# A change to a kernel

A Trainium2 kernel in Tile. Each change is traced through the code before it is run; then its result is given, and at the end why.

## The inputs

From the reference program:

~~~python
kernel_name = 'mk_seq_preln_d2_jaxref_r8_b7c2e4'
~~~

The reference program's inputs, by name, type and shape:

~~~text
L0_attn_x: float32 [8, 1024, 128]
L0_attn_Wq: float32 [256, 128]
L0_attn_Wkv_down: float32 [64, 128]
L0_attn_Wk_up: float32 [256, 64]
L0_attn_Wv_up: float32 [256, 64]
L0_attn_Wo: float32 [128, 256]
L0_ffn_gate_w: float32 [14, 128]
L0_ffn_w1: float32 [14, 128, 256]
L0_ffn_b1: float32 [14, 256]
L0_ffn_w2: float32 [14, 256, 128]
L0_ffn_b2: float32 [14, 128]
L1_attn_Wq: float32 [128, 128]
L1_attn_Wk: float32 [128, 128]
L1_attn_Wv: float32 [128, 128]
L1_attn_Wo: float32 [128, 128]
L1_ffn_router_w: float32 [8, 128]
L1_ffn_W1: float32 [8, 128, 512]
L1_ffn_b1: float32 [8, 512]
L1_ffn_W2: float32 [8, 512, 128]
L1_ffn_b2: float32 [8, 128]
~~~

## The kernel

This version passes the check below. Parts that the changes do not touch are left out, as marked.

~~~python
from contextlib import ExitStack
import concourse.bass as bass
import concourse.tile as tile
from concourse import mybir
# ... lines 5 to 10 stand in the diff
PSUM = bass.MemoryType.PSUM
P = 128
NB = 8
T = 1024
D = 128
CPB = T // P
NCHUNK = NB * CPB
LN_EPS = 1e-5
HD0 = 32
SCALE0 = HD0 ** -0.5
# ... lines 21 to 26 stand in the diff
E1, F1 = 8, 512
K1 = F1 // P
CAP1 = 1280
STEPS1 = 29
NOT_AN_EXPERT = 1000.0
BLK = 512
# ... lines 33 to 44 stand in the diff
    keep = ctx.enter_context(tc.tile_pool(name="keep", bufs=1))
    stat = ctx.enter_context(tc.tile_pool(name="stat", bufs=2))
    xs = []
    for b in range(NB):
        xb = keep.tile([P, CPB, D], F32, name=f"x{b}", tag=f"x{b}")
        xs.append(xb)
    nc.sync.dma_start(out=xs[0], in_=x[0].rearrange("(c p) d -> p c d", p=P))
    cst = keep.tile([P, C_END], F32, name="cst")
    nc.scalar.dma_start(out=cst, in_=consts)
    ident = cst[:, C_ID:C_ID + P]
    causal = cst[:, C_CAUS:C_CAUS + P]
    below = cst[:, C_LOW:C_LOW + P]
    blockdiag = cst[:, C_BD:C_BD + H1 * VW]
    headmask = cst[:, C_HM:C_HM + 4]
    scanmask = cst[:, C_SCAN:C_SCAN + NCHUNK]
    ones = keep.tile([P, P], F32, name="ones")
# ... lines 61 to 67 stand in the diff
        st = stat.tile([P, CPB, 6], F32, name="bnst")
        for c in range(CPB):
            nc.vector.bn_stats(st[:, c, :], xs[b][:, c, :])
            nc.vector.bn_aggr(mvs[b][:, c, :], st[:, c, :])
        ve = stat.tile([P, CPB], F32, name="ve")
        nc.vector.tensor_scalar(ve, mvs[b][:, :, 1], LN_EPS, None, ALU.add)
        nc.gpsimd.tensor_tensor(rstds[b], ve, mhalf, ALU.pow)
    def ln_apply(dst, b, c):
        nc.vector.tensor_scalar(
            dst, xs[b][:, c, :], mvs[b][:, c, 0:1], rstds[b][:, c:c + 1], ALU.subtract, ALU.mult
        )
    def ln_pieces(b, work, psum, ptag):
        xn = []
        def first():
            ln_stats(b)
            xn.append(work.tile([P, CPB, D], F32, name="xn"))
        def half(h):
            tp = psum.tile([P, CPK, P], F32, name="tp", tag=ptag)
            for i in range(CPK):
                c = h * CPK + i
                ln_apply(xn[0][:, c, :], b, c)
                nc.tensor.transpose(tp[:, i, :], xn[0][:, c, :], ident)
            nc.vector.tensor_copy(xT[b][:, h * BLK:(h + 1) * BLK], tp.rearrange("p c t -> p (c t)"))
        return [first, lambda: half(0), lambda: half(1)]
    def probabilities(b, w_sb, ne, psum, ptag):
        lg = psum.tile([P, CPB, ne], F32, name="lg", tag=ptag)
        for c in range(CPB):
            nc.tensor.matmul(
                lg[:, c, :], lhsT=xT[b][:, c * P:(c + 1) * P], rhs=w_sb, start=True, stop=True
            )
        shape = [P, CPB, ne]
        mx = stat.tile([P, CPB], F32, name="mx")
        nc.vector.tensor_reduce(mx, lg, AX.X, ALU.max)
        pr = stat.tile(shape, F32, name="pr", tag=f"pr{ne}")
        nc.vector.tensor_tensor(pr, lg, mx.unsqueeze(2).to_broadcast(shape), ALU.subtract)
        nc.scalar.activation(pr, pr, AF.Exp)
        sm = stat.tile([P, CPB], F32, name="sm")
        nc.vector.tensor_reduce(sm, pr, AX.X, ALU.add)
# ... lines 106 to 112 stand in the diff
        cand = stat.tile(shape, F32, name="cand", tag=f"cand{ne}")
        nc.vector.tensor_tensor(cand, pr, pm.unsqueeze(2).to_broadcast(shape), ALU.is_equal)
# ... lines 115 to 130 stand in the diff
        wkd_sb = wts.tile([P, R0], F32, name="wkd_sb")
        nc.scalar.dma_start(out=wkd_sb, in_=wkd)
        wku_sb = wts.tile([R0, 2 * P], F32, name="wku_sb")
        nc.scalar.dma_start(out=wku_sb, in_=wku)
        wq_sb = wts.tile([P, 2 * P], F32, name="wq_sb")
        nc.scalar.dma_start(out=wq_sb, in_=wq)
        wvu_sb = wts.tile([R0, 8 * HD0], F32, name="wvu_sb")
        nc.scalar.dma_start(out=wvu_sb, in_=wvu)
        wo0_sb = wts.tile([P, 2, D], F32, name="wo0_sb")
        nc.scalar.dma_start(out=wo0_sb, in_=wo0.rearrange("(g p) d -> p g d", p=P))
        gate_sb = wts.tile([P, E0], F32, name="gate_sb")
        nc.scalar.dma_start(out=gate_sb, in_=gate)
        ones_h = wts.tile([P, P], BF16, name="ones_h")
# ... lines 144 to 157 stand in the diff
                        xn[0][:, c, :], xs[b][:, c, :], mvs[b][:, c, 0:1], rstds[b][:, c:c + 1],
                        ALU.subtract, ALU.mult,
                    )
            def half(h):
                tp = bank((P, CPK, P), "tp")
                for i in range(CPK):
                    nc.tensor.transpose(tp[:, i, :], xn[0][:, h * CPK + i, :], ident)
                nc.scalar.copy(xT[b][:, h * BLK:(h + 1) * BLK], tp.rearrange("p c t -> p (c t)"))
            return [first, lambda: half(0), lambda: half(1)]
        def prep_batch(b):
            kvls[b] = kvl = work.tile([R0, T], F32, name="kvl")
            vs[b] = v = work.tile([P, CPB, 8 * HD0], F32, name="v")
            outs[b] = work.tile([P, 2, T], F32, name="outT")
            def latent(h):
                ps = bank(name="lat")
                cols = slice(h * BLK, (h + 1) * BLK)
                nc.tensor.matmul(ps[:R0, :], lhsT=wkd_sb, rhs=xT[b][:, cols], start=True, stop=True)
                nc.scalar.copy(kvl[:, cols], ps[:R0, :])
            def values(c2):
                ps = bank((P, 2, 8 * HD0), "val")
                for i in range(2):
                    c = 2 * c2 + i
                    nc.tensor.matmul(
                        ps[:, i, :], lhsT=kvl[:, c * P:(c + 1) * P], rhs=wvu_sb, start=True, stop=True
# ... lines 182 to 188 stand in the diff
        def prep_group(n):
# ... lines 190 to 205 stand in the diff
                r = slice(32 * h, 32 * h + 32)
                ps = bank(name="big")
                nc.tensor.matmul(
                    ps, lhsT=qTs[n][r, qc * P:(qc + 1) * P], rhs=kTs[n][r, kb * BLK:(kb + 1) * BLK],
                    start=True, stop=True,
# ... lines 211 to 222 stand in the diff
            nc.vector.tensor_tensor(parts[2], rest, parts[1], ALU.subtract)
            for i in range(3):
                for h in range(4):
                    row = 32 * h + i
                    nc.sync.dma_start(
                        out=nbs[n][row:row + 1, qb * BLK:(qb + 1) * BLK].rearrange("o (c t) -> o c t", c=CPK),
                        in_=parts[i][CPK * h:CPK * (h + 1), :],
                    )
        def scores(n, qb, kc, hp, e):
            cols = slice(qb * BLK, (qb + 1) * BLK)
            for h in (2 * hp, 2 * hp + 1):
                r = slice(32 * h, 32 * h + 32)
                r3 = slice(32 * h, 32 * h + 3)
                st = bank(name="st")
                nc.tensor.matmul(st, lhsT=ones_h[r3, :], rhs=nbs[n][r3, cols], start=True, stop=False)
                nc.tensor.matmul(
                    st, lhsT=kTs[n][r, kc * P:(kc + 1) * P], rhs=qTs[n][r, cols], start=False, stop=True
# ... lines 240 to 242 left out
        def weigh(n, qb, kc, e, den):
            b, g = divmod(n, 2)
            key = (n, qb, den)
            if kc == 0:
                vds[key] = pvd.tile([P, BLK], F32, name="den" if den else "num")
            for h in range(4):
                c0 = (4 * g + h) * HD0
                nc.tensor.matmul(
                    vds[key][32 * h:32 * h + 32, :],
                    lhsT=ones[:, :HD0] if den else vs[b][:, kc, c0:c0 + HD0], rhs=e[:, h, :],
                    start=kc == 0, stop=kc == CPB - 1,
                )
            if kc == CPB - 1:
                s = work.tile([P, BLK], F32, name="dens" if den else "nums")
                nc.scalar.copy(s, vds.pop(key))
                if den:
                    top = tops.pop()
                    def divide(i):
                        cols = slice(i * 64, (i + 1) * 64)
                        nc.vector.reciprocal(s[:, cols], s[:, cols])
                        nc.gpsimd.tensor_tensor(
                            outs[b][:, g, qb * BLK + i * 64:qb * BLK + (i + 1) * 64], top[:, cols], s[:, cols],
                            ALU.mult,
                        )
                    return [lambda i=i: divide(i) for i in range(BLK // 64)]
                tops.append(s)
            return []
        def finish_batch(b):
            def project(h):
                ps = bank((P, CPK, D), "op")
                for i in range(CPK):
                    c = h * CPK + i
                    for g in range(2):
                        nc.tensor.matmul(
                            ps[:, i, :], lhsT=outs[b][:, g, c * P:(c + 1) * P], rhs=wo0_sb[:, g, :],
                            start=g == 0, stop=g == 1,
# ... lines 279 to 302 stand in the diff
            qc, kb, hp = u // 4, (u // 2) % 2, u % 2
            largest(n, qc, kb, 1 - hp)
        for piece in prep_batch(0) + prep_group(0):
            piece()
        more = prep_group(1)
        for u in range(len(HALF)):
            smax_step(0, u)
            if u % 16 == 15:
# ... lines 311 to 314 left out
        for n in range(NG):
            b, g = divmod(n, 2)
            pieces = []
            if g == 0 and b + 1 < NB:
# ... lines 319 to 323 left out
            if n + 2 < NG:
                pieces.append(None)
            done, queue = 0, []
            for p in pieces:
                queue += prep_group(n + 2) if p is None else list(p)
            for u, (qb, kc, hp) in enumerate(HALF):
                if hp == 0:
                    e = work.tile([P, 4, BLK], F32, name="e", bufs=3)
# ... lines 332 to 336 left out
                if weighing is not None:
                    dividing += weigh(*weighing, den=hp == 1)
                if dividing:
                    dividing.pop(0)()
                if hp == 1:
                    weighing = (n, qb, kc, e)
                upto = (u + 1) * len(queue) // len(HALF)
                for piece in queue[done:upto]:
                    piece()
                done = upto
        weigh(*weighing, den=False)
        for piece in weigh(*weighing, den=True):
            piece()
# ... lines 350 to 424 stand in the diff
    w1_sb, w2_sb = [], []
    for e in range(E1):
        t = late.tile([P, F1], F32, name=f"W1_{e}", tag=f"W1_{e}")
        nc.sync.dma_start(out=t, in_=w1b[e])
        w1_sb.append(t)
        t = late.tile([P, K1, D], F32, name=f"W2_{e}", tag=f"W2_{e}")
        nc.sync.dma_start(out=t, in_=w2b[e].rearrange("(k p) d -> p k d", p=P))
        w2_sb.append(t)
    b1_sb = late.tile([P, E1, K1], F32, name="B1_sb")
    nc.scalar.dma_start(out=b1_sb, in_=b1b)
    b2_sb = late.tile([E1, D], F32, name="B2_sb")
    nc.scalar.dma_start(out=b2_sb, in_=b2b)
    b2_0 = late.tile([P, D], F32, name="B2_0")
    nc.scalar.dma_start(out=b2_0, in_=b2b[0:1, :].to_broadcast([P, D]))
    with ExitStack() as ph:
        wts = ph.enter_context(tc.tile_pool(name="c_w", bufs=1))
        work = ph.enter_context(tc.tile_pool(name="c_work", bufs=2))
        pa = ph.enter_context(tc.tile_pool(name="c_pa", bufs=4, space=PSUM))
        po = ph.enter_context(tc.tile_pool(name="c_po", bufs=2, space=PSUM))
        pm = ph.enter_context(tc.tile_pool(name="c_pm", bufs=2, space=PSUM))
        wq_sb = wts.tile([P, D], F32, name="wq1_sb")
        nc.scalar.dma_start(out=wq_sb, in_=wq1)
        wkv_sb = wts.tile([P, 2 * D], F32, name="wkv1_sb")
        nc.scalar.dma_start(out=wkv_sb, in_=wkv1)
        wo_sb = wts.tile([P, D], F32, name="wo1_sb")
        nc.scalar.dma_start(out=wo_sb, in_=wo1)
        router_sb = wts.tile([P, E1], F32, name="router_sb")
        nc.scalar.dma_start(out=router_sb, in_=router)
        def linear_attention(b):
            for piece in ln_pieces(b, work, pm, "pm"):
                piece()
            qT = work.tile([P, T], F32, name="qT1")
            kT = work.tile([P, T], F32, name="kT1")
            for h in range(2):
                cols = slice(h * BLK, (h + 1) * BLK)
                for dst, w in ((qT, wq_sb), (kT, wkv_sb[:, :D])):
                    ps = pm.tile([P, BLK], F32, name="ps", tag="pm")
                    nc.tensor.matmul(ps, lhsT=w, rhs=xT[b][:, cols], start=True, stop=True)
                    nc.vector.tensor_scalar(dst[:, cols], ps, 0.0, FEPS, ALU.max, ALU.add)
            qm = work.tile([P, 4, T], F32, name="qm", bufs=1)
            for j in range(4):
                nc.vector.tensor_scalar(qm[:, j, :], qT, headmask[:, j:j + 1], None, ALU.mult)
            state = work.tile([P, H1 * VW], F32, name="state", bufs=3)
            nc.gpsimd.memset(state, 0.0)
            for h in range(2):
                att = work.tile([P, CPK, D], F32, name="att")
                for i in range(CPK):
                    c = h * CPK + i
                    cols = slice(c * P, (c + 1) * P)
                    ps = pm.tile([P, 2 * D], F32, name="ps", tag="pm")
                    nc.tensor.matmul(ps, lhsT=xT[b][:, cols], rhs=wkv_sb, start=True, stop=True)
                    kk = work.tile([P, D], F32, name="kk")
                    nc.vector.tensor_scalar(kk, ps[:, :D], 0.0, FEPS, ALU.max, ALU.add)
                    va = work.tile([P, H1, VW], F32, name="va")
                    nc.gpsimd.memset(va[:, :, HD1:VW], 1.0)
                    nc.scalar.copy(
                        va[:, :, :HD1], ps[:, D:].rearrange("p (h m) -> p h m", h=H1)
                    )
                    am = work.tile([P, H1, P], F32, name="am")
                    for g in range(4):
                        r = slice(32 * g, 32 * g + 32)
                        a = pa.tile([P, 4, P], F32, name="a")
                        nc.tensor.matmul(a, lhsT=kT[r, cols], rhs=qm[r, :, cols], start=True, stop=True)
                        nc.vector.tensor_tensor(
                            am[:, 4 * g:4 * g + 4, :], a,
                            causal.unsqueeze(1).to_broadcast([P, 4, P]), ALU.mult,
                        )
                    o = po.tile([P, H1, VW], F32, name="o")
                    nc.tensor.matmul(
                        o.rearrange("p h m -> p (h m)"), lhsT=qT[:, cols], rhs=state,
# ... lines 495 to 501 left out
                    if c < CPB - 1:
                        ps = pm.tile([P, H1 * VW], F32, name="ps", tag="pm")
# ... lines 504 to 506 left out
                        add = work.tile([P, H1 * VW], F32, name="add")
                        nc.vector.tensor_tensor(add, ps, blockdiag, ALU.mult)
                        after = work.tile([P, H1 * VW], F32, name="state", bufs=3)
                        nc.gpsimd.tensor_tensor(after, state, add, ALU.add)
                        state = after
                    z = work.tile([P, H1], F32, name="z")
                    nc.vector.tensor_scalar(z, o[:, :, HD1], FEPS, None, ALU.add)
                    nc.vector.reciprocal(z, z)
                    nc.vector.tensor_tensor(
                        att[:, i, :].rearrange("p (h m) -> p h m", h=H1), o[:, :, :HD1],
                        z.unsqueeze(2).to_broadcast([P, H1, HD1]), ALU.mult,
                    )
# ... lines 519 to 525 stand in the diff
                    nc.tensor.matmul(py[:, i, :], lhsT=attT[:, i, :], rhs=wo_sb, start=True, stop=True)
                xv = xs[b][:, h * CPK:(h + 1) * CPK, :]
                nc.vector.tensor_tensor(xv, py, xv, ALU.add)
        def route(b):
            for piece in ln_pieces(b, work, pm, "pm"):
                piece()
            pr = probabilities(b, router_sb, E1, pm, "pm")
            top = first_of_largest(pr, E1, cst[:, C_I8:C_I8 + E1], ohs[b])
            nc.vector.tensor_tensor(
# ... lines 535 to 541 stand in the diff
        route(NB - 1)
    with ExitStack() as ph:
        res = ph.enter_context(tc.tile_pool(name="d_res", bufs=1))
        work = ph.enter_context(tc.tile_pool(name="d_work", bufs=2))
        ph_ps = ph.enter_context(tc.tile_pool(name="d_ph", bufs=4, space=PSUM))
        py_ps = ph.enter_context(tc.tile_pool(name="d_py", bufs=2, space=PSUM))
        pc_ps = ph.enter_context(tc.tile_pool(name="d_pc", bufs=2, space=PSUM))
        ys = [res.tile([P, CPK, D], F32, name=f"y{i}", tag=f"y{i}") for i in range(NBLK)]
        y0s = [res.tile([P, CPK, D], F32, name=f"y0{i}", tag=f"y0{i}") for i in range(NBLK)]
        def hidden1(blk, e):
            b, h = divmod(blk, 2)
            g = work.tile([P, K1, BLK], F32, name="h")
            for k in range(K1):
                ps = ph_ps.tile([P, BLK], F32, name="ph")
                nc.tensor.matmul(
                    ps, lhsT=w1_sb[e][:, k * P:(k + 1) * P],
                    rhs=xT[b][:, h * BLK:(h + 1) * BLK], start=True, stop=True,
                )
                if k % 2:
                    nc.vector.tensor_scalar(g[:, k, :], ps, b1_sb[:, e, k:k + 1], 0.0, ALU.add, ALU.max)
                else:
                    nc.scalar.activation(g[:, k, :], ps, AF.Relu, bias=b1_sb[:, e, k:k + 1])
            return g
        def output1(blk, e, g):
            b, h = divmod(blk, 2)
            y = ys[blk]
            if e == 0:
# ... lines 569 to 575 stand in the diff
                    nc.tensor.matmul(pb[:, i, :], lhsT=ohT[:, i, :], rhs=b2_sb, start=True, stop=True)
                nc.scalar.copy(y, pb)
            py = py_ps.tile([P, CPK, D], F32, name="py")
            for i in range(CPK):
                for k in range(K1):
                    nc.tensor.matmul(
                        py[:, i, :], lhsT=g[:, k, i * P:(i + 1) * P], rhs=w2_sb[e][:, k, :],
                        start=k == 0, stop=k == K1 - 1,
                    )
            if e == 0:
                nc.vector.tensor_tensor(
                    y0s[blk], py, b2_0.unsqueeze(1).to_broadcast([P, CPK, D]), ALU.add
                )
            for i in range(CPK):
                nc.vector.scalar_tensor_tensor(
                    y[:, i, :], py[:, i, :], ohs[b][:, h * CPK + i, e:e + 1], y[:, i, :],
                    ALU.mult, ALU.add,
                )
        full = [P, E1, NCHUNK]
        thr = res.tile([P, E1], F32, name="thr")
        nc.vector.memset(thr, 0.0)
        cmp = res.tile(full, F32, name="cmp")
        def wide(t):
            return t.unsqueeze(2).to_broadcast(full)
        def count(t):
            n = work.tile([P, E1], F32, name="n")
            nc.vector.tensor_reduce(n, t, AX.X, ALU.add)
            ps = pc_ps.tile([P, E1], F32, name="pc", tag="pc")
            nc.tensor.matmul(ps, lhsT=ones, rhs=n, start=True, stop=True)
            return ps
        def narrow(i):
            bit = 0.5 ** i
            cand = work.tile([P, E1], F32, name="candidate")
            nc.vector.tensor_scalar(cand, thr, bit, None, ALU.add)
            nc.vector.tensor_tensor(cmp, pv, wide(cand), ALU.is_ge)
            n = count(cmp)
            up = work.tile([P, E1], F32, name="up")
            nc.vector.tensor_scalar(up, n, float(CAP1), bit, ALU.is_ge, ALU.mult)
            nc.vector.tensor_tensor(thr, thr, up, ALU.add)
        kept = res.tile([P, NCHUNK], F32, name="kept")
        drop = res.tile([P, NCHUNK], F32, name="drop")
        def decide():
# ... lines 618 to 621 left out
            at = res.tile(full, F32, name="at")
            nc.vector.tensor_tensor(at, pv, wide(thr), ALU.is_equal)
            flat = "p e c -> p (e c)"
            before = pc_ps.tile(full, F32, name="pc", tag="pc")
            nc.tensor.matmul(before.rearrange(flat), lhsT=below, rhs=at.rearrange(flat), start=True, stop=True)
            total = pc_ps.tile(full, F32, name="pc", tag="pc")
# ... lines 628 to 638 left out
            nc.vector.tensor_scalar(cmp, pv, 0.0, None, ALU.is_gt)
            nc.vector.tensor_tensor(above, above, cmp, ALU.mult)
            nc.vector.tensor_reduce(kept, above.rearrange("p e c -> p c e"), AX.X, ALU.add)
            nc.vector.tensor_scalar(drop, kept, -1.0, 1.0, ALU.mult, ALU.add)
        last = None
        n = 0
        for blk in range(NBLK):
            for e in range(E1):
                g = hidden1(blk, e)
                if last is not None:
                    output1(*last)
                last = (blk, e, g)
# ... lines 651 to 656 left out
        output1(*last)
        for blk in range(NBLK):
            b, h = divmod(blk, 2)
            for i in range(CPK):
                c = h * CPK + i
                xv = xs[b][:, c, :]
                cc = b * CPB + c
                nc.vector.scalar_tensor_tensor(
                    xv, ys[blk][:, i, :], kept[:, cc:cc + 1], xv, ALU.mult, ALU.add
                )
                nc.vector.scalar_tensor_tensor(
                    xv, y0s[blk][:, i, :], drop[:, cc:cc + 1], xv, ALU.mult, ALU.add
                )
            nc.sync.dma_start(
                out=out[b, h * BLK:(h + 1) * BLK, :].rearrange("(c p) d -> p c d", p=P),
                in_=xs[b][:, h * CPK:(h + 1) * CPK, :],
            )
def _constants(np):
    c = np.zeros((P, C_END), np.float32)
    p = np.arange(P)
    c[:, C_ID:C_ID + P] = np.eye(P)
    c[:, C_CAUS:C_CAUS + P] = p[None, :] >= p[:, None]
    c[:, C_LOW:C_LOW + P] = p[:, None] < p[None, :]
    c[:, C_BD:C_BD + H1 * VW] = np.repeat(p[:, None] // HD1 == np.arange(H1)[None, :], VW, axis=1)
    c[:, C_HM:C_HM + 4] = (p[:, None] // HD1) % 4 == np.arange(4)[None, :]
# ... lines 682 to 687 stand in the diff
    import concourse.bacc as bacc
    from concourse.bass_utils import run_bass_kernel_spmd
    a = {k: np.asarray(v) for k, v in inputs.items()}
    given = {
        "x": a["L0_attn_x"],
        "wq": a["L0_attn_Wq"].T,
        "wkd": a["L0_attn_Wkv_down"].T,
        "wku": a["L0_attn_Wk_up"].T,
# ... lines 696 to 705 stand in the diff
        "router": a["L1_ffn_router_w"].T,
        "w1b": a["L1_ffn_W1"],
        "b1b": a["L1_ffn_b1"].reshape(E1, K1, P).transpose(2, 0, 1),
        "w2b": a["L1_ffn_W2"],
        "b2b": a["L1_ffn_b2"],
        "consts": _constants(np),
    }
    nc = bacc.Bacc("TRN2", target_bir_lowering=False, num_devices=1)
    arrays, args = {}, []
    for name, v in given.items():
        v = np.ascontiguousarray(v)
        arrays[f"in_{name}"] = v
        args.append(nc.dram_tensor(f"in_{name}", v.shape, mybir.dt.from_np(v.dtype), kind="ExternalInput").ap())
    args.append(nc.dram_tensor("out_x", (NB, T, D), F32, kind="ExternalOutput").ap())
# ... lines 720 to 723 left out
~~~

## The check

Each version is built for the chip and then run in the instruction-level simulator with its race detector on. The run must end, and the outputs must be finite and agree with the reference within bounds. A version can fail by a data race, a semaphore race, a deadlock, NaN or inf, wrong values, a read of memory that it has not written, or a refusal by the build. The simulator fills memory that was never written with NaN and refuses most reads of bytes that still belong to an earlier tile. Tile gives a tile its slot at its first write; tiles of one tag take their slots in the order in which the code first writes them, while other ready work may be reordered; a deadlock over slots is found when the kernel is built. The race detector takes semaphore waits and drains, with what follows from them, as order. Queue order serves between TensorE's matmuls and transposes, except in the row-tile case below; on another engine it does not order a compute instruction's write after an earlier compute instruction's read, whatever the distance. It also counts as data races, when nothing orders them, two engines on one PSUM bank and 32-partition quadrant, reads included; two matmuls from different row tiles of one tiling mode into one bank and quadrant; and two Pool instructions in which different Q7 cores both read or both write the same 16 partitions, the cores being counted from each operand's start partition. A wait on an engine's compute instruction covers its earlier compute instructions. Most reads of SBUF or PSUM bytes last written under another tensor's name are refused, padding included.

## Change 1, to the kernel above

~~~diff
--- before.py
+++ after.py
@@ -5,6 +5,7 @@
 from concourse._compat import with_exitstack
 F32 = mybir.dt.float32
 BF16 = mybir.dt.bfloat16
+U32 = mybir.dt.uint32
 AF = mybir.ActivationFunctionType
 ALU = mybir.AluOpType
 AX = mybir.AxisListType
@@ -21,6 +22,13 @@
 R0 = 64
 E0, F0 = 14, 256
 K0 = F0 // P
+CAP0 = NB * T
+TW0 = 256
+TI0 = TW0 // P
+NT0 = 2 * NB * T // TW0 + E0
+ROWS0 = E0 * CAP0 + NT0 * TW0
+B_W1, B_W2, B_B1, B_B2 = 0, F0, F0 + K0 * D, F0 + K0 * D + K0
+B_END = B_B2 + D
 H1, HD1 = 16, 8
 VW = HD1 + 1
 FEPS = 1e-6
@@ -33,12 +41,14 @@
 CPK = BLK // P
 NBLK = NB * T // BLK
 C_ID, C_CAUS, C_LOW, C_BD, C_HM, C_I14, C_I8, C_SCAN = 0, 128, 256, 384, 528, 532, 546, 554
-C_END = 618
+C_TW = 618
+C_J = C_TW + CAP0 // TW0
+C_END = C_J + NT0
 @with_exitstack
 def tile_two_layers(
     ctx: ExitStack,
     tc: tile.TileContext,
-    x, wq, wkd, wku, wvu, wo0, gate, w1a, b1a, w2a, b2a,
+    x, wq, wkd, wku, wvu, wo0, gate, blob0,
     wq1, wkv1, wo1, router, w1b, b1b, w2b, b2b, consts, out,
 ):
     nc = tc.nc
@@ -61,7 +71,7 @@
     nc.gpsimd.memset(ones, 1.0)
     mhalf = keep.tile([P, CPB], F32, name="mhalf")
     nc.gpsimd.memset(mhalf, -0.5)
-    xT = [keep.tile([P, T], F32, name=f"xT{b}", tag=f"xT{b}") for b in range(NB)]
+    xT = [None] * NB
     mvs = [keep.tile([P, CPB, 2], F32, name=f"mv{b}", tag=f"mv{b}") for b in range(NB)]
     rstds = [keep.tile([P, CPB], F32, name=f"rs{b}", tag=f"rs{b}") for b in range(NB)]
     def ln_stats(b):
@@ -106,7 +116,7 @@
         nc.vector.reciprocal(sm, sm)
         nc.vector.tensor_tensor(pr, pr, sm.unsqueeze(2).to_broadcast(shape), ALU.mult)
         return pr
-    def first_of_largest(pr, ne, indices, oh):
+    def first_of_largest(pr, ne, indices, oh, fi=None):
         shape = [P, CPB, ne]
         pm = stat.tile([P, CPB], F32, name="pm")
         nc.vector.tensor_reduce(pm, pr, AX.X, ALU.max)
@@ -115,16 +125,28 @@
         nc.vector.scalar_tensor_tensor(
             cand, cand, -NOT_AN_EXPERT, indices.unsqueeze(1).to_broadcast(shape), ALU.mult, ALU.add
         )
-        fi = stat.tile([P, CPB], F32, name="fi")
+        if fi is None:
+            fi = stat.tile([P, CPB], F32, name="fi")
         nc.vector.tensor_reduce(fi, cand, AX.X, ALU.min)
         nc.vector.tensor_tensor(oh, cand, fi.unsqueeze(2).to_broadcast(shape), ALU.is_equal)
         return pm
     layer0 = ctx.enter_context(ExitStack())
-    walls = layer0.enter_context(tc.tile_pool(name="walls", bufs=1))
-    wall = [walls.tile([P, CPB, E0], F32, name=f"wall{b}", tag=f"wall{b}") for b in range(NB)]
+    routes = layer0.enter_context(tc.tile_pool(name="routes", bufs=1))
+    dram = ctx.enter_context(tc.tile_pool(name="dram", bufs=1, space=bass.MemoryType.DRAM))
+    rows_in = dram.tile([ROWS0, D], F32, name="rows_in")
+    rows_out = dram.tile([NT0 * TW0, D], F32, name="rows_out")
+    chosen = routes.tile([P, 2, NB, CPB], F32, name="chosen")
+    shares = routes.tile([P, 2, NB, CPB], F32, name="shares")
+    ranks = routes.tile([P, 2, NB, CPB], F32, name="ranks")
+    counts = routes.tile([P, E0], F32, name="counts")
+    nc.gpsimd.memset(counts, 0.0)
+    found = routes.tile([P, NB, 2, CPB], U32, name="found")
+    layer0w = ctx.enter_context(ExitStack())
+    blob = layer0w.enter_context(tc.tile_pool(name="blob", bufs=1)).tile([P, E0, B_END], F32, name="blob")
     with ExitStack() as ph:
         wts = ph.enter_context(tc.tile_pool(name="a_w", bufs=1))
         work = ph.enter_context(tc.tile_pool(name="a_work", bufs=2))
+        stat0 = ph.enter_context(tc.tile_pool(name="a_stat", bufs=2))
         sc = ph.enter_context(tc.tile_pool(name="a_sc", bufs=6, space=PSUM))
         pvd = ph.enter_context(tc.tile_pool(name="a_pvd", bufs=1, space=PSUM))
         ph.enter_context(tc.manual_schedule(engines={mybir.EngineType.PE}))
@@ -144,14 +166,15 @@
         nc.gpsimd.memset(ones_h, 1.0)
         for b in range(1, NB):
             nc.sync.dma_start(out=xs[b], in_=x[b].rearrange("(c p) d -> p c d", p=P))
+        nc.sync.dma_start(out=blob, in_=blob0)
         kvls, vs, outs = {}, {}, {}
         qTs, kTs, nmps, nbs = {}, {}, {}, {}
         def bank(shape=(P, BLK), name="sc"):
             return sc.tile(list(shape), F32, name=name, tag="sc")
-        def ln_pieces0(b):
-            xn = []
+        def ln_pieces0(b, xn):
             def first():
                 ln_stats(b)
+                xT[b] = work.tile([P, T], F32, name="xT")
                 xn.append(work.tile([P, CPB, D], F32, name="xn"))
                 for c in range(CPB):
                     nc.gpsimd.tensor_scalar(
@@ -182,7 +205,7 @@
                     )
                 nc.scalar.copy(v[:, 2 * c2:2 * c2 + 2, :], ps)
             return (
-                ln_pieces0(b)
+                ln_pieces0(b, [])
                 + [lambda h=h: latent(h) for h in range(2)]
                 + [lambda c2=c2: values(c2) for c2 in range(CPB // 2)]
             )
@@ -190,16 +213,16 @@
             b, g = divmod(n, 2)
             qTs[n] = qT = work.tile([P, T], F32, name="qT", bufs=3)
             kTs[n] = kT = work.tile([P, T], F32, name="kT", bufs=3)
-            nmps[n] = stat.tile([P, 4, CPB, 2], F32, name="nmp")
+            nmps[n] = stat0.tile([P, 4, CPB, 2], F32, name="nmp")
             nbs[n] = work.tile([P, T], BF16, name="nb")
             def project(dst, w, src, h):
                 cols = slice(h * BLK, (h + 1) * BLK)
                 ps = bank(name="prj")
-                nc.tensor.matmul(ps, lhsT=w[:, g * P:(g + 1) * P], rhs=src[:, cols], start=True, stop=True)
+                nc.tensor.matmul(ps, lhsT=w[:, g * P:(g + 1) * P], rhs=src[b][:, cols], start=True, stop=True)
                 nc.scalar.copy(dst[:, cols], ps)
             return [
                 lambda dst=dst, w=w, src=src, h=h: project(dst, w, src, h)
-                for h in range(2) for dst, w, src in ((qT, wq_sb, xT[b]), (kT, wku_sb, kvls[b]))
+                for h in range(2) for dst, w, src in ((qT, wq_sb, xT), (kT, wku_sb, kvls))
             ]
         def largest(n, qc, kb, hp):
             for h in (2 * hp, 2 * hp + 1):
@@ -211,12 +234,12 @@
                 )
                 nc.vector.tensor_reduce(nmps[n][:, h, qc, kb:kb + 1], ps, AX.X, ALU.max, negate=True)
         def spread(n, qb):
-            nm = stat.tile([P, 4, CPK], F32, name="nm")
+            nm = stat0.tile([P, 4, CPK], F32, name="nm")
             nc.vector.tensor_reduce(nm, nmps[n][:, :, qb * CPK:(qb + 1) * CPK, :], AX.X, ALU.min)
             ps = bank(name="nmt")
             nc.tensor.transpose(ps[:4 * CPK, :P], nm.rearrange("p h c -> p (h c)"), ident)
-            parts = [stat.tile([4 * CPK, P], BF16, name=f"part{i}") for i in range(3)]
-            rest = stat.tile([4 * CPK, P], F32, name="rest_m")
+            parts = [stat0.tile([4 * CPK, P], BF16, name=f"part{i}") for i in range(3)]
+            rest = stat0.tile([4 * CPK, P], F32, name="rest_m")
             nc.vector.tensor_copy(parts[0], ps[:4 * CPK, :P])
             nc.vector.tensor_tensor(rest, ps[:4 * CPK, :P], parts[0], ALU.subtract)
             nc.vector.tensor_copy(parts[1], rest)
@@ -279,24 +302,58 @@
                         )
                 xv = xs[b][:, h * CPK:(h + 1) * CPK, :]
                 nc.vector.tensor_tensor(xv, ps, xv, ALU.add)
+            xn, picked = [], []
             def weights():
                 pr = probabilities(b, gate_sb, E0, sc, "sc")
                 shape = [P, CPB, E0]
                 i14 = cst[:, C_I14:C_I14 + E0]
-                oh1 = stat.tile(shape, F32, name="oh1")
-                oh2 = stat.tile(shape, F32, name="oh2")
-                p1 = first_of_largest(pr, E0, i14, oh1)
-                rest = stat.tile(shape, F32, name="rest")
+                oh1 = stat0.tile(shape, F32, name="oh1")
+                oh2 = stat0.tile(shape, F32, name="oh2", bufs=1)
+                picked.extend((oh1, oh2))
+                p1 = first_of_largest(pr, E0, i14, oh1, chosen[:, 0, b, :])
+                rest = stat0.tile(shape, F32, name="rest", bufs=1)
                 nc.vector.scalar_tensor_tensor(rest, oh1, -2.0, pr, ALU.mult, ALU.add)
-                p2 = first_of_largest(rest, E0, i14, oh2)
-                s = stat.tile([P, CPB], F32, name="s12")
+                p2 = first_of_largest(rest, E0, i14, oh2, chosen[:, 1, b, :])
+                s = stat0.tile([P, CPB], F32, name="s12")
                 nc.vector.tensor_tensor(s, p1, p2, ALU.add)
                 nc.vector.tensor_scalar(s, s, 1e-10, None, ALU.max)
                 nc.vector.reciprocal(s, s)
-                nc.vector.tensor_tensor(oh1, oh1, oh2, ALU.add)
-                nc.vector.tensor_tensor(oh1, oh1, pr, ALU.mult)
-                nc.vector.tensor_tensor(wall[b], oh1, s.unsqueeze(2).to_broadcast(shape), ALU.mult)
-            return [lambda: project(0), lambda: project(1)] + ln_pieces0(b) + [weights]
+                for k, p in enumerate((p1, p2)):
+                    nc.vector.tensor_tensor(shares[:, k, b, :], p, s, ALU.mult)
+            def places():
+                shape = [P, CPB, E0]
+                flat = "p c e -> p (c e)"
+                both = stat0.tile(shape, F32, name="rest", bufs=1)
+                nc.vector.tensor_tensor(both, picked[0], picked[1], ALU.add)
+                ahead = stat0.tile(shape, F32, name="ahead", bufs=1)
+                nc.vector.tensor_copy(ahead[:, 0, :], counts)
+                for c in range(CPB - 1):
+                    nc.vector.tensor_tensor(ahead[:, c + 1, :], ahead[:, c, :], both[:, c, :], ALU.add)
+                nc.vector.tensor_tensor(counts, ahead[:, CPB - 1, :], both[:, CPB - 1, :], ALU.add)
+                ps = bank(shape, "rk")
+                nc.tensor.matmul(
+                    ps.rearrange(flat), lhsT=below, rhs=both.rearrange(flat), start=True, stop=False
+                )
+                nc.tensor.matmul(
+                    ps.rearrange(flat), lhsT=ones, rhs=ahead.rearrange(flat), start=False, stop=True
+                )
+                at = stat0.tile([P, 2, CPB], U32, name="at")
+                for k in range(2):
+                    pick = stat0.tile(shape, F32, name="cand", tag=f"cand{E0}")
+                    nc.vector.tensor_tensor(pick, ps, picked[k], ALU.mult)
+                    nc.vector.tensor_reduce(ranks[:, k, b, :], pick, AX.X, ALU.add)
+                    nc.vector.scalar_tensor_tensor(
+                        at[:, k, :], chosen[:, k, b, :], float(CAP0), ranks[:, k, b, :], ALU.mult, ALU.add
+                    )
+                for c in range(CPB):
+                    for k in range(2):
+                        ins = nc.gpsimd.indirect_dma_start(
+                            out=rows_in, out_offset=bass.IndirectOffsetOnAxis(ap=at[:, k, c:c + 1], axis=0),
+                            in_=xn[0][:, c, :], in_offset=None,
+                        )
+                        tc.declare_no_dep(ins.ins, group="rows_in", reason="rows are distinct")
+                        tc.add_to_no_dep_group("rows_in", ins.ins)
+            return [lambda: project(0), lambda: project(1)] + ln_pieces0(b, xn) + [weights, places]
         NG = 2 * NB
         HALF = [(qb, kc, hp) for qb in range(2) for kc in range(CPB) for hp in range(2)]
         def smax_step(n, u):
@@ -350,75 +407,136 @@
         for piece in finish_batch(NB - 1):
             piece()
     with ExitStack() as ph:
-        wts = ph.enter_context(tc.tile_pool(name="b_w", bufs=1))
+        tab = ph.enter_context(tc.tile_pool(name="b_tab", bufs=1))
         work = ph.enter_context(tc.tile_pool(name="b_work", bufs=2))
-        ph_ps = ph.enter_context(tc.tile_pool(name="b_ph", bufs=2, space=PSUM))
-        py_ps = ph.enter_context(tc.tile_pool(name="b_py", bufs=3, space=PSUM))
-        b1_sb = wts.tile([P, E0, K0], F32, name="b1_sb")
-        nc.scalar.dma_start(out=b1_sb, in_=b1a)
-        b2_sb = wts.tile([E0, D], F32, name="b2_sb")
-        nc.scalar.dma_start(out=b2_sb, in_=b2a)
-        w1_sb, w2_sb = [], []
-        for e in range(E0):
-            t = wts.tile([P, F0], F32, name=f"w1_{e}", tag=f"w1_{e}")
-            nc.sync.dma_start(out=t, in_=w1a[e])
-            w1_sb.append(t)
-            t = wts.tile([P, K0, D], F32, name=f"w2_{e}", tag=f"w2_{e}")
-            nc.sync.dma_start(out=t, in_=w2a[e].rearrange("(k p) d -> p k d", p=P))
-            w2_sb.append(t)
-        accs = {}
-        def hidden0(blk, e):
-            b, h = divmod(blk, 2)
-            g = work.tile([P, K0, BLK], F32, name="g", bufs=3)
-            ps = ph_ps.tile([P, K0, BLK], F32, name="ph")
+        px = ph.enter_context(tc.tile_pool(name="b_px", bufs=2, space=PSUM))
+        ph_ps = ph.enter_context(tc.tile_pool(name="b_ph", bufs=3, space=PSUM))
+        py_ps = ph.enter_context(tc.tile_pool(name="b_py", bufs=2, space=PSUM))
+        pc = ph.enter_context(tc.tile_pool(name="b_pc", bufs=1, space=PSUM))
+        tot = pc.tile([P, E0], F32, name="tot")
+        nc.tensor.matmul(tot, lhsT=ones, rhs=counts, start=True, stop=True)
+        per = CAP0 // TW0
+        grid = tab.tile([P, E0, per], F32, name="grid")
+        nc.vector.tensor_tensor(
+            grid, tot.unsqueeze(2).to_broadcast([P, E0, per]),
+            cst[:, C_TW:C_TW + per].unsqueeze(1).to_broadcast([P, E0, per]), ALU.is_gt,
+        )
+        tiles = tab.tile([P, E0], F32, name="tiles")
+        nc.vector.tensor_reduce(tiles, grid, AX.X, ALU.add)
+        upto = tab.tile([P, E0], F32, name="upto")
+        nc.vector.tensor_tensor_scan(upto, ones[:, :E0], tiles, 0.0, ALU.mult, ALU.add)
+        jshape = [1, NT0, E0]
+        past = tab.tile(jshape, F32, name="past")
+        nc.vector.tensor_tensor(
+            past, upto[0:1].unsqueeze(1).to_broadcast(jshape),
+            cst[0:1, C_J:C_J + NT0].unsqueeze(2).to_broadcast(jshape), ALU.is_le,
+        )
+        ej = tab.tile([1, NT0], F32, name="ej")
+        nc.vector.tensor_reduce(ej, past, AX.X, ALU.add)
+        nc.vector.tensor_scalar(ej, ej, float(E0 - 1), None, ALU.min)
+        exp_j = tab.tile([1, NT0], mybir.dt.int32, name="exp_j")
+        nc.vector.tensor_copy(exp_j, ej)
+        hop = tab.tile([1, E0], F32, name="hop")
+        nc.vector.tensor_scalar(hop, tiles[0:1], float(-TW0), float(CAP0), ALU.mult, ALU.add)
+        nc.vector.tensor_tensor(past, past, hop.unsqueeze(1).to_broadcast(jshape), ALU.mult)
+        rj = tab.tile([1, NT0], F32, name="rj")
+        nc.vector.tensor_reduce(rj, past, AX.X, ALU.add)
+        nc.vector.scalar_tensor_tensor(rj, cst[0:1, C_J:C_J + NT0], float(TW0), rj, ALU.mult, ALU.add)
+        row_j = tab.tile([1, NT0], mybir.dt.int32, name="row_j")
+        nc.vector.tensor_copy(row_j, rj)
+        def fetch(j):
+            r = nc.sync.value_load(row_j[0:1, j:j + 1], min_val=0, max_val=ROWS0 - TW0)
+            t = work.tile([P, TI0, D], F32, name="xr", bufs=6)
+            nc.sync.dma_start(
+                out=t, in_=rows_in[bass.ds(r, TW0), :].rearrange("(p i) d -> p i d", i=TI0)
+            )
+            return t
+        def stage(j):
+            e = nc.vector.value_load(exp_j[0:1, j:j + 1], min_val=0, max_val=E0 - 1)
+            t = work.tile([P, 1, B_END], F32, name="wt", bufs=3)
+            nc.vector.tensor_copy(t, blob[:, bass.ds(e, 1), :])
+            return t[:, 0, :]
+        def turn(t):
+            ps = px.tile([P, TI0, P], F32, name="px")
+            for i in range(TI0):
+                nc.tensor.transpose(ps[:, i, :], t[:, i, :], ident)
+            xt = work.tile([P, TW0], F32, name="xt", bufs=3)
+            nc.vector.tensor_copy(xt, ps.rearrange("p i t -> p (i t)"))
+            return xt
+        def hidden0(w, xt):
+            g = work.tile([P, K0, TW0], F32, name="g", bufs=3)
+            ps = ph_ps.tile([P, K0, TW0], F32, name="ph")
             for k in range(K0):
                 nc.tensor.matmul(
-                    ps[:, k, :], lhsT=w1_sb[e][:, k * P:(k + 1) * P],
-                    rhs=xT[b][:, h * BLK:(h + 1) * BLK], start=True, stop=True,
-                )
-                nc.scalar.activation(g[:, k, :], ps[:, k, :], AF.Gelu, bias=b1_sb[:, e, k:k + 1])
+                    ps[:, k, :], lhsT=w[:, B_W1 + k * P:B_W1 + (k + 1) * P], rhs=xt, start=True, stop=True
+                )
+                nc.scalar.activation(g[:, k, :], ps[:, k, :], AF.Gelu, bias=w[:, B_B1 + k:B_B1 + k + 1])
             return g
-        def output0(blk, e, g):
-            b, h = divmod(blk, 2)
-            if e == 0:
-                acc = work.tile([P, CPK, D], F32, name="acc")
-                accs[blk] = acc
-                tp = py_ps.tile([P, CPK, P], F32, name="py")
-                for i in range(CPK):
-                    ln_apply(acc[:, i, :], b, h * CPK + i)
-                    nc.tensor.transpose(tp[:E0, i, :], wall[b][:, h * CPK + i, :], ident)
-                wT = work.tile([E0, CPK, P], F32, name="wT")
-                nc.vector.tensor_copy(wT, tp[:E0])
-                pb = py_ps.tile([P, CPK, D], F32, name="py")
-                for i in range(CPK):
-                    nc.tensor.matmul(pb[:, i, :], lhsT=wT[:, i, :], rhs=b2_sb, start=True, stop=True)
-                nc.vector.tensor_tensor(acc, pb, acc, ALU.add)
-            acc = accs[blk]
-            py = py_ps.tile([P, CPK, D], F32, name="py")
-            for i in range(CPK):
+        def output0(j, w, g):
+            ps = py_ps.tile([P, TI0, D], F32, name="py")
+            for i in range(TI0):
                 for k in range(K0):
                     nc.tensor.matmul(
-                        py[:, i, :], lhsT=g[:, k, i * P:(i + 1) * P], rhs=w2_sb[e][:, k, :],
-                        start=k == 0, stop=k == K0 - 1,
+                        ps[:, i, :], lhsT=g[:, k, i * P:(i + 1) * P],
+                        rhs=w[:, B_W2 + k * D:B_W2 + (k + 1) * D], start=k == 0, stop=k == K0 - 1,
                     )
-            for i in range(CPK):
+            y = work.tile([P, TI0, D], F32, name="y", bufs=4)
+            nc.vector.tensor_tensor(
+                y, ps, w[:, B_B2:B_B2 + D].unsqueeze(1).to_broadcast([P, TI0, D]), ALU.add
+            )
+            nc.gpsimd.dma_start(
+                out=rows_out[j * TW0:(j + 1) * TW0, :].rearrange("(p i) d -> p i d", i=TI0), in_=y
+            )
+        with tc.manual_schedule(
+            engines={mybir.EngineType.PE, mybir.EngineType.DVE, mybir.EngineType.SP}
+        ):
+            made, ahead = [], [fetch(j) for j in range(4)]
+            ready = [(stage(0), turn(ahead.pop(0)))]
+            for j in range(NT0):
+                if j + 4 < NT0:
+                    ahead.append(fetch(j + 4))
+                if ahead:
+                    ready.append((stage(j + 1), turn(ahead.pop(0))))
+                w, xt = ready.pop(0)
+                made.append((j, w, hidden0(w, xt)))
+                if len(made) > 1:
+                    output0(*made.pop(0))
+            output0(*made.pop(0))
+        base = tab.tile([P, E0], F32, name="base")
+        nc.vector.tensor_tensor(base, upto, tiles, ALU.subtract)
+        nc.vector.tensor_scalar(base, base, float(TW0), None, ALU.mult)
+        shape = [P, CPB, E0]
+        for b in range(NB):
+            for k in range(2):
+                pick = work.tile(shape, F32, name="pick")
+                nc.vector.tensor_tensor(
+                    pick, chosen[:, k, b, :].unsqueeze(2).to_broadcast(shape),
+                    cst[:, C_J:C_J + E0].unsqueeze(1).to_broadcast(shape), ALU.is_equal,
+                )
+                nc.vector.tensor_tensor(pick, pick, base.unsqueeze(1).to_broadcast(shape), ALU.mult)
+                to = work.tile([P, CPB], F32, name="to")
+                nc.vector.tensor_reduce(to, pick, AX.X, ALU.add)
+                nc.vector.tensor_tensor(found[:, b, k, :], to, ranks[:, k, b, :], ALU.add)
+    layer0w.close()
+    def combine(b, work):
+        got = work.tile([P, 2, CPB, D], F32, name="got")
+        for c in range(CPB):
+            for k in range(2):
+                nc.gpsimd.indirect_dma_start(
+                    out=got[:, k, c, :], out_offset=None, in_=rows_out,
+                    in_offset=bass.IndirectOffsetOnAxis(ap=found[:, b, k, c:c + 1], axis=0),
+                )
+        acc = work.tile([P, CPB, D], F32, name="acc", bufs=1)
+        for c in range(CPB):
+            ln_apply(acc[:, c, :], b, c)
+            for k in range(2):
                 nc.vector.scalar_tensor_tensor(
-                    acc[:, i, :], py[:, i, :], wall[b][:, h * CPK + i, e:e + 1], acc[:, i, :],
-                    ALU.mult, ALU.add,
-                )
-            if e == E0 - 1:
-                nc.vector.tensor_scalar(acc, acc, -100.0, 100.0, ALU.max, ALU.min)
-                xv = xs[b][:, h * CPK:(h + 1) * CPK, :]
-                nc.gpsimd.tensor_tensor(xv, xv, acc, ALU.add)
-        last = None
-        for blk in range(NBLK):
-            for e in range(E0):
-                g = hidden0(blk, e)
-                if last is not None:
-                    output0(*last)
-                last = (blk, e, g)
-        output0(*last)
-    layer0.close()
+                    acc[:, c, :], got[:, k, c, :], shares[:, k, b, c:c + 1], acc[:, c, :], ALU.mult, ALU.add
+                )
+        nc.vector.tensor_scalar(acc, acc, -100.0, 100.0, ALU.max, ALU.min)
+        nc.gpsimd.tensor_tensor(xs[b], xs[b], acc, ALU.add)
+    tokens = ctx.enter_context(tc.tile_pool(name="tokens", bufs=1))
+    xT = [tokens.tile([P, T], F32, name=f"xT{b}", tag=f"xT{b}") for b in range(NB)]
     ohs = [keep.tile([P, CPB, E1], F32, name=f"oh{b}", tag=f"oh{b}") for b in range(NB)]
     pv = keep.tile([P, E1, NCHUNK], F32, name="pv")
     late = ctx.enter_context(tc.tile_pool(name="late", bufs=1))
@@ -519,7 +637,7 @@
                 tp = pm.tile([P, CPK, P], F32, name="ps", tag="pm")
                 for i in range(CPK):
                     nc.tensor.transpose(tp[:, i, :], att[:, i, :], ident)
-                attT = work.tile([P, CPK, P], F32, name="attT")
+                attT = work.tile([P, CPK, P], F32, name="attT", bufs=1)
                 nc.scalar.copy(attT, tp)
                 py = pm.tile([P, CPK, D], F32, name="ps", tag="pm")
                 for i in range(CPK):
@@ -535,7 +653,10 @@
                 pv[:, :, b * CPB:(b + 1) * CPB].rearrange("p e c -> p c e"), ohs[b],
                 top.unsqueeze(2).to_broadcast([P, CPB, E1]), ALU.mult,
             )
+        combine(0, work)
         for b in range(NB):
+            if b + 1 < NB:
+                combine(b + 1, work)
             linear_attention(b)
             if b:
                 route(b - 1)
@@ -569,7 +690,7 @@
                 tp = py_ps.tile([P, CPK, P], F32, name="py")
                 for i in range(CPK):
                     nc.tensor.transpose(tp[:E1, i, :], ohs[b][:, h * CPK + i, :], ident)
-                ohT = work.tile([E1, CPK, P], F32, name="ohT")
+                ohT = work.tile([E1, CPK, P], F32, name="ohT", bufs=1)
                 nc.vector.tensor_copy(ohT, tp[:E1])
                 pb = py_ps.tile([P, CPK, D], F32, name="py")
                 for i in range(CPK):
@@ -682,6 +803,8 @@
     c[:, C_I14:C_I14 + E0] = np.arange(E0) + NOT_AN_EXPERT
     c[:, C_I8:C_I8 + E1] = np.arange(E1) + NOT_AN_EXPERT
     c[:, C_SCAN:C_SCAN + NCHUNK] = np.arange(NCHUNK) > 0
+    c[:, C_TW:C_TW + CAP0 // TW0] = np.arange(CAP0 // TW0) * TW0
+    c[:, C_J:C_J + NT0] = np.arange(NT0)
     return c
 def kernel(**inputs):
     import numpy as np
@@ -696,10 +819,15 @@
         "wvu": a["L0_attn_Wv_up"].T,
         "wo0": a["L0_attn_Wo"].T,
         "gate": a["L0_ffn_gate_w"].T,
-        "w1a": a["L0_ffn_w1"],
-        "b1a": a["L0_ffn_b1"].reshape(E0, K0, P).transpose(2, 0, 1),
-        "w2a": a["L0_ffn_w2"],
-        "b2a": a["L0_ffn_b2"],
+        "blob0": np.concatenate(
+            [
+                a["L0_ffn_w1"].transpose(1, 0, 2),
+                a["L0_ffn_w2"].reshape(E0, K0, P, D).transpose(2, 0, 1, 3).reshape(P, E0, K0 * D),
+                a["L0_ffn_b1"].reshape(E0, K0, P).transpose(2, 0, 1),
+                np.broadcast_to(a["L0_ffn_b2"], (P, E0, D)),
+            ],
+            axis=2,
+        ),
         "wq1": a["L1_attn_Wq"].T,
         "wkv1": np.concatenate([a["L1_attn_Wk"].T, a["L1_attn_Wv"].T], axis=1),
         "wo1": a["L1_attn_Wo"].T,
~~~

### Trace

1. The diff in order.
 - Constants: CAP0=8192, TW0=256, TI0=2, NT0=2·8·1024/256+14=78, ROWS0=14·8192+78·256=134656, B_END=256+256+2+128=642. `cst` grows to 728 columns.
 - Arguments: four layer-0 weight tensors become `blob0`.
 - `xT` leaves `keep`; layer 0 makes it in `a_work`, later layers in `tokens`.
 - `first_of_largest` may write its index into `chosen`.
 - New pools: `routes`, `dram` (`rows_in`, `rows_out`), `blob`, `a_stat`.
 - `finish_batch` gains `places`, which ranks tokens and scatters rows of `xn` to `rows_in`.
 - Phase b: counts, scan, tables, 78 dynamic tiles over 2+3+2+1 PSUM banks, results to `rows_out`.
 - `combine` gathers from `rows_out`; `attT` and `ohT` get one slot.

2. Is phase a within SBUF? Printed tiles, bytes per partition:
 - `keep`: 32768+2912+512+32+512+256+2048+2048 = 41088.
 - `stat`: 2·1760 = 3520. `routes`: 2112. `blob`: 14·642·4 = 35952, padded 35968. `a_w`: 4672.
 - `a_work`: xn, xT, kvl 24576; v and outT 32768; qT and kT 24576; nb 4096; e 24576; dens and nums 8192; total 118784.
 - `a_stat`: 512+128+1536+1024+896+448+448+64+448+128+896 = 6528.
 The sum is 212672. The Trainium skill's SBUF page leaves about 208 KiB, about 212,800 bytes, after the descriptor scratch. It fits by only about 150 bytes as far as the printed tiles go.

3. Do the other phases fit? In phase c, `keep`, `stat`, `routes`, `tokens` 32768 and `late` 33920 give 113408. The printed work tiles give about 89152 and the weights about 2080, near 204640 in all. This is below the limit. Phase b is smaller. PSUM in phase b is 8 banks, each tile at most 1 KiB.

4. Can `xT[b]` be the wrong tile? `project` now evaluates `src[b]` when the piece runs. `xT[b]` is bound in `first()` of `prep_batch(b)`. Both groups of batch b are projected before its attention, so before `finish_batch(b)` rebinds it. At most one preparing and one finishing `xT` live at once, against two slots. The queueing lines 319-323 are left out. Nothing printed breaks this.

5. Are the ranks right? `counts` is kept per partition. `ahead[:, c]` is `counts` plus the earlier chunks. `below` adds lower partitions of the same chunk, and `ones` sums `ahead` over all partitions. At b=0, c=0 the rank is the number of earlier tokens choosing that expert. `chosen` holds the index, because −1000 cancels the +1000 for equal entries. `at` = 8192·e + rank is at most 114687, exact in fp32. The indices are distinct, which `declare_no_dep` relies on, so the scatters need no mutual order. A fetch is not in that group; its dependency on the scatters stays with Tile.

6. Tile tables: `upto` is the inclusive scan of tiles per expert. `past` is 1 where `upto <= j`, so `ej` counts finished experts. `rj` = 256·j + Σ(8192 − 256·tiles) gives 8192·e + 256·(j − tiles before). For j=0 this is row 0 when expert 0 has tokens. For j at or past the total U of tiles, `rj` = 14·8192 + 256·(j−U); at most 114688+256·(77−64) = 118016, inside the bound. `base·256 + rank` addresses the same row in `rows_out`, and both sides use `(p i)`. The indexing agrees.

7. Slots in the b loop: at trip j `stage(j+1)` takes `wt` while j−1 and j are live, three of three; tile j−2 was last used by `output0(j-2)` on trip j−1, before this stage on DVE. `fetch` runs four ahead, with six `xr` slots. At j=73 the last fetch, 77, is issued; at j=76 `ahead` empties; at j=77 no stage runs. The final `output0` drains the list. No cycle appears.

8. PSUM use: `ph` holds both k halves in one bank, with ACT reading half 0 while PE would write half 1. Tile serialises same-bank pairs of two engines within a tensor. `pick` reads one PSUM operand. `blob` is read by VectorE with a register offset in a free dimension. No Pool instruction touches PSUM.

9. Who writes the bytes `fetch` reads? The only writer of `rows_in` is
 `out=rows_in, out_offset=bass.IndirectOffsetOnAxis(ap=at[:, k, c:c + 1], axis=0)`.
 It runs 8·8·2 = 128 times with 128 rows, so 16384 rows are written. The reader is
 `out=t, in_=rows_in[bass.ds(r, TW0), :]...`
 for 78 tiles of 256, so 19968 rows. The read tiles are disjoint: each used tile lies inside its expert's range, and later ones follow row 114688. At least 3584 of the rows read are never written, for any routing. Is there an initial fill? `rows_in = dram.tile([ROWS0, D], ...)` is followed by no memset or DMA into it. Unchanged omitted lines cannot name this new tensor. The gap is real.

10. Does the padding stay harmless? The tail rows of an expert's last tile and every tile j ≥ U still hold the NaN fill when `fetch` reads them. `turn` applies `nc.tensor.transpose(ps[:, i, :], t[:, i, :], ident)`. The Trainium skill's tensor-engine page describes this as `in.T @ identity` in a transpose mode. If the products are formed, NaN·0 spreads a padding row over every token of its 128-row group, and those real rows are gathered. If the data is only moved, NaN stays in padding columns of `xt`. Even then, by the arithmetic alone, matmul, Gelu, the bias add and `rows_out` would carry it. Column isolation holds afterwards, and `combine` gathers only real ranks. So the final outputs might stay clean under exact movement, but NaN occurs on the way regardless.

11. Remaining places: `combine` waits through Tile on all `rows_out` stores; `found` is written before its gather. `ln_apply` uses the second normalisation's statistics, and `linear_attention(b)` renews them only after `combine(b)`. The layer-0 result is clamped before the add, but the Trainium skill does not say that a max/min removes NaN, so that clamp is no closure.

12. Ranking: the unwritten rows of `rows_in` are read on every schedule and for every routing, since 19968 exceeds 16384. The first consequence is NaN arriving at the transposes and the layer-0 expert pass. It could also be named a read of never-written memory, but here the fill shows itself as NaN. A lesser risk is the order of the grouped scatters against the fetches, for which no fault was found. The forecast is a failure by NaN.

Verdict before the run: it produces NaN or inf (chance of passing: 13 in 100).

### Result

The version produced NaN or inf.

~~~text
NonfiniteError: rows_in_97 has 512 nan elements, 1.5625%
~~~

## Trying a fix

Step 9 already found this fault. One fetch reads 256 rows of 128 values from `rows_in`; 512 NaN elements are four whole rows, 1.5625% of those 32768. A repair must give every row a finite value before the scatters, because the unwritten rows depend on routing.

~~~diff
--- before.py
+++ after.py
@@ -136,4 +136,10 @@
     rows_in = dram.tile([ROWS0, D], F32, name="rows_in")
     rows_out = dram.tile([NT0 * TW0, D], F32, name="rows_out")
+    for r0 in range(0, ROWS0, CAP0):
+        nr = min(CAP0, ROWS0 - r0)
+        nc.sync.dma_start(
+            out=rows_in[r0:r0 + nr, :].rearrange("(n p) d -> p n d", p=P),
+            in_=ones.unsqueeze(1).to_broadcast([P, nr // P, D]),
+        )
     chosen = routes.tile([P, 2, NB, CPB], F32, name="chosen")
     shares = routes.tile([P, 2, NB, CPB], F32, name="shares")
~~~

Seventeen DMAs cover all 134656 rows with 1.0 from `ones`, and no SBUF is added. The fills lie outside the no-dependency group, so Tile should order the scatters after them. Padding rows then stay finite and are never gathered. The risks are the broadcast source on 8192-row DMAs, and a race among scatters, fetches or gathers that the NaN stop hid. The indexing traced clean, so a pass is more likely than not. Chance of passing: 70 in 100.

The patched version passed the check.

The run confirms that finite rows close the fault and that Tile accepts the broadcast source; it was not run on a chip. The patch cures the fault. That a repair "must give every row" a value is too strong: only 19968 of the 134656 rows are fetched. It spends DRAM writes on the rest, makes the scatters wait for the fills, and in the code puts the fills ahead of the later `nc.sync` loads.

## Why change 1 failed

The rule that decides the case comes from the stated check: memory that was never written holds NaN, and a version fails by NaN, which here the message reports in the rows that a fetch reads. Before the change the layer-0 experts read `xT[b]`, which was written in full, so no padding rows existed. The 4 NaN rows fit the tail of an expert's last tile with 252 tokens; a tile past the last expert would be wholly NaN.

On a chip those rows hold leftover DRAM bytes. Whether a leftover NaN or inf would spread through the transpose to real tokens was not run; if it does not spread, the padding is never gathered.

The trace in hindsight. Step 9 decided it.

Step 12 is false in "The first consequence is NaN arriving at the transposes": the message names the source that `fetch` reads, ahead of any transpose.

The row counts in step 9 hold. Step 3 is false in "each tile at most 1 KiB": `ph` is `[P, K0, TW0]` in F32, 2·256·4 = 2048 bytes, a whole bank; the eight banks still suffice. The result leaves open step 10's question whether the transpose spreads NaN. Step 4 partly rested on left-out lines. The lesser risk in step 12, scatters against fetches, is no established fault; the patched version keeps that grouping and raised no race, which settles nothing for the chip.

To carry over. When a change packs variable-length groups into a DRAM buffer and reads it back in fixed-size tiles, count rows written against rows read, and find who writes the tail of each group and the spare tiles.
